# A change to a kernel

A Trainium2 kernel in raw Bass. Each change is traced through the code before it is run; then its result is given, and at the end why.

## The inputs

From the reference program:

~~~python
kernel_name = 'mk_decoder_postln_d2_seqx_r8_329c3f'
~~~

The reference program's inputs, by name, type and shape:

~~~text
x: float32 [32, 128, 128]
ctx_1024: float32 [32, 120, 128]
mask_1x1xSxS2_fk1: float32 [1, 1, 128, 120]
mask_Bx1xSxS2_ff0: float32 [32, 1, 128, 120]
L0_attn_Wq: float32 [128, 128]
L0_attn_Wk: float32 [128, 128]
L0_attn_Wv: float32 [128, 128]
L0_attn_Wc: float32 [128, 128]
L0_attn_terrace_mix: float32 [64]
L0_attn_index_decays: float32 [16, 64]
L0_attn_mega_decays: float32 [16]
L0_xattn_Wq: float32 [128, 128]
L0_xattn_bq: float32 [128]
L0_xattn_Wk: float32 [128, 128]
L0_xattn_bk: float32 [128]
L0_xattn_Wv: float32 [128, 128]
L0_xattn_bv: float32 [128]
L0_xattn_Wo: float32 [128, 128]
L0_xattn_bo: float32 [128]
L0_ffn_router_w: float32 [128, 8]
L0_ffn_w1: float32 [8, 128, 352]
L0_ffn_v1: float32 [8, 128, 352]
L0_ffn_w2: float32 [8, 352, 128]
L0_ffn_bias: float32 [128]
L1_attn_w_qkv: float32 [384, 128]
L1_attn_w_conv1: float32 [128]
L1_xattn_wq: float32 [128, 16, 8]
L1_xattn_wk: float32 [128, 16, 8]
L1_xattn_wv: float32 [128, 16, 8]
L1_xattn_wo: float32 [16, 8, 128]
L1_ffn_weight: float8_e4m3fn [128, 128]
L1_ffn_weight_scale: float32 []
L1_ffn_bias: float32 [128]
~~~

## The kernel

This version passes the check below. Parts that the changes do not touch are left out, as marked.

~~~python
from contextlib import ExitStack
import numpy as np
import concourse.bass as bass
from concourse import mybir
ALU = mybir.AluOpType
ACT = mybir.ActivationFunctionType
AX = mybir.AxisListType
F32 = mybir.dt.float32
F16 = mybir.dt.float16
I32 = mybir.dt.int32
U8 = mybir.dt.uint8
NSEQ, S, D, S2 = 32, 128, 128, 120
H, DH, SEG = 16, 8, 64
NB = 4
NG = NSEQ // NB
NJ, NQ = 4, 4
TERM = 32
NE, FF = 8, 352
CH = [(e, q, min(128, FF - 128 * q)) for e in range(NE) for q in range(3)]
POSITIONS = [("A", 0), ("A", 1), ("A", 2), ("A", 3), ("E", 0), ("E", 1), ("B", 0), ("E", 2), ("B", 1), ("E", 3),
             ("B", 2), ("B", 3)]
# ... lines 22 to 28 stand in the diff
    CHUNKS_AT[_at] = _c
assert len(CHUNKS_AT) == len(CH)
AGENT_PE = {(0, 2): (1,), (0, 3): (2,), (1, 0): (3,), (1, 1): (4,), (1, 3): (5,), (2, 0): (6,), (2, 1): (7,),
            (2, 2): (8,), (3, 0): (9,), (3, 1): (10,), (3, 2): (11,)}
AGENT_DVE = {(0, 3): (2,), (1, 0): (3,), (1, 1): (4,), (1, 2): ("softmax c",), (1, 3): (5,), (2, 0): (6,),
             (2, 1): (7,), (2, 2): (8,), (2, 3): ("softmax n",), (3, 0): (9,), (3, 1): (10,), (3, 2): (11,)}
# ... lines 35 to 41 stand in the diff
        return
    eng.wait_ge(sem, value)
def turn_of(i):
    if not isinstance(i, int):
        return True, True, STEPS * i - 2 * NB, 4
    ab, e = 0 <= i < NG, E_LATE <= i < NG + E_LATE
    before = 2 * NB * min(i, NG) + NB * max(0, i - E_LATE)
    return ab, e, before, before % STEPS
def slot_at(i, p):
    if p < 0:
        return slot_at(i - 1, p + STEPS) if not isinstance(i, int) or i > 0 else None
    ab, e, before, mod = turn_of(i)
    here = {"A": ab, "B": ab, "E": e}
    st, b = POSITIONS[p]
    if not here[st]:
        return None
    rank = sum(here[s] for s, _ in POSITIONS[:p])
    return st, b, (i - E_LATE if st == "E" else i), before + rank, (mod + rank) % STEPS
def others_of(i):
    if not isinstance(i, int):
        return i - 1, i - 2, i - 3
    return [i - late if 0 <= i - late < NG else None for late in (1, 2, 3)]
def program(eng, step):
    for i in range(3):
        for p in range(STEPS):
            step(i, p)
    with eng.Fori(3, NG) as i:
        for p in range(STEPS):
            step(i, p)
    for i in range(NG, LAST + 1):
        for p in range(STEPS if i < LAST else TAIL):
            step(i, p)
def decoder(nc, x_d, ctx_d, mask0_d, mask1_d, w_d, bias_d, terrace_d, decay_d, mega_d, rw_d, w1_d, v1_d,
            w2_d, conv_d, w8_d, wscale_d, ident_d, causal_d, block_d, lower_d, out_d):
    with ExitStack() as ctx:
        def sb(name, shape, dt=F32):
            return ctx.enter_context(nc.sbuf_tensor(name, shape, dt))
        def ps(name):
            return ctx.enter_context(nc.psum_tensor(name, [128, 512], F32))
        def sem(name):
            return ctx.enter_context(nc.semaphore(name))
        pS = [ps("pS0"), ps("pS1")]
        pT = ps("pT")
# ... lines 85 to 87 left out
        ident = sb("ident", [128, 128])
        ident16 = sb("ident16", [128, 128], F16)
        causal = sb("causal", [128, 128])
        block_diag = sb("block_diag", [128, 128])
        lower = sb("lower", [128, NE * NE + NE])
# ... lines 93 to 95 left out
        mask0 = sb("mask0", [128, S2])
        mix = sb("mix", [128, 4])
        decay = sb("decay", [SEG, H])
        mega = sb("mega", [SEG, H])
        rw = sb("rw", [128, NE])
        w1h, w1l = sb("w1h", [128, NE, FF], F16), sb("w1l", [128, NE, FF], F16)
        v1h, v1l = sb("v1h", [128, NE, FF], F16), sb("v1l", [128, NE, FF], F16)
        w2 = sb("w2", [128, NE, 3, 128])
        conv = sb("conv", [128, 1])
        u_col = sb("u_col", [128, 1])
        w8raw = sb("w8raw", [128, 128], U8)
# ... lines 107 to 109 left out
        wscale = sb("wscale", [128, 1])
# ... lines 111 to 125 left out
        qT32 = sb("qT32", [128, DEEP, SEG])
        v32 = sb("v32", [128, DEEP, 128])
        vh = sb("vh", [128, DEEP, H, DH + 1], F16)
        vl = sb("vl", [128, DEEP, H, DH + 1], F16)
# ... lines 130 to 139 stand in the diff
        carry_w = sb("carry_w", [SEG, H])
        carry_h = sb("carry_h", [SEG, H], F16)
        carry_l = sb("carry_l", [SEG, H], F16)
        yo = sb("yo", [128, 2, 128])
        pcs = sb("pcs", [SEG, H])
        vp = sb("vp", [SEG, 128])
# ... lines 146 to 154 left out
        gT32 = sb("gT32", [128, NB, 128])
        gTh, gTl = sb("gTh", [128, NB * 128], F16), sb("gTl", [128, NB * 128], F16)
# ... lines 157 to 165 stand in the diff
        gmv = {s: sb(f"gmv{s}", [128, NB, 2]) for s in "CDF"}
        gve = {s: sb(f"gve{s}", [128, NB]) for s in "CDF"}
# ... lines 168 to 171 left out
        dstat = sb("dstat", [NB, 4])
        fq = sb("fq", [128, 3, NB, 128])
# ... lines 174 to 179 stand in the diff
        s_xT, s_xT_ev = sem("s_xT"), sem("s_xT_ev")
        s_proj, s_proj_ev, s_qT_ev = sem("s_proj"), sem("s_proj_ev"), sem("s_qT_ev")
        s_hi, s_split, s_vhi, s_vsplit = sem("s_hi"), sem("s_split"), sem("s_vhi"), sem("s_vsplit")
        s_splitT, s_splitT_ev = sem("s_splitT"), sem("s_splitT_ev")
        s_score, s_max, s_shift, s_exp = (sem(n) for n in ("s_score", "s_max", "s_shift", "s_exp"))
        s_PT, s_PTh, s_PTl, s_pv = sem("s_PT"), sem("s_PTh"), sem("s_PTl"), sem("s_pv")
        s_pch, s_pcl = sem("s_pch"), sem("s_pcl")
        s_rz, s_rzt, s_yo = sem("s_rz"), sem("s_rzt"), sem("s_yo")
        s_rl, s_rlh, s_rll, s_pcs, s_vp, s_kv, s_kvm, s_lin, s_lin_ev = (sem(n) for n in (
            "s_rl", "s_rlh", "s_rll", "s_pcs", "s_vp", "s_kv", "s_kvm", "s_lin", "s_lin_ev"))
        s_y = sem("s_y")
        s_yT, s_yT_ev, s_proj_out = sem("s_yT"), sem("s_yT_ev"), sem("s_proj_out")
        s_res, s_resb, s_st, s_mv, s_ve, s_rstd = (sem(n) for n in ("s_res", "s_resb", "s_st", "s_mv", "s_ve", "s_rstd"))
        s_ln = {"A": sem("s_lnA"), "B": sem("s_lnB"), "E": sem("s_lnE")}
        s_gT, s_gT_ev, s_gTl = sem("s_gT"), sem("s_gT_ev"), sem("s_gTl")
        s_rt, s_rt_dve, s_rt_exp = sem("s_rt"), sem("s_rt_dve"), sem("s_rt_exp")
        s_gate, s_val, s_gelu, s_h, s_y2, s_yw, s_acc = (sem(n) for n in (
            "s_gate", "s_val", "s_gelu", "s_h", "s_y2", "s_yw", "s_acc"))
        s_gst, s_gmv, s_gve, s_grs, s_gln = ({s: sem(f"s_{n}{s}") for s in "CDF"}
                                             for n in ("gst", "gmv", "gve", "grs", "gln"))
        s_dpe, s_ddve, s_dact = sem("s_dpe"), sem("s_ddve"), sem("s_dact")
        s_fpe, s_fdve, s_fact = sem("s_fpe"), sem("s_fdve"), sem("s_fact")
        block = ctx.enter_context(nc.Block())
        def mw(st):
            return S if st == "A" else S2
# ... lines 205 to 208 left out
        DPE, DDVE, DACT = 11, 18, 4
        FDVE = 13
        @block.sync
        def _(sp):
            def load_x(n):
                reach(sp, s_ln["A"], NB * n)
                sp.dma_start(x0[:], x_d[bass.ds(n * NB, NB)].rearrange("b t d -> t b d")).then_inc(s_x, 16)
            def load_ctxB(n):
                reach(sp, s_ln["B"], NB * n)
                sp.dma_start(ctxB[0:S2], ctx_d[bass.ds(n * NB, NB)].rearrange("b t d -> t b d")).then_inc(s_ctxB, 16)
            def load_E(n):
                reach(sp, s_ln["E"], NB * n)
                sp.dma_start(ctxE[0:S2], ctx_d[bass.ds(n * NB, NB)].rearrange("b t d -> t b d")).then_inc(s_ctxE, 16)
                sp.dma_start(mask1[:], mask1_d[bass.ds(n * NB, NB)].rearrange("b o t m -> t (b o) m")).then_inc(s_mask1, 16)
# ... lines 223 to 269 stand in the diff
                if st == "A":
                    pe.wait_ge(s_x, (n + 1) * 16)
                elif st == "B":
                    pe.wait_ge(s_ln["A"], n * NB + (b + 1))
                    pe.wait_ge(s_ctxB, (n + 1) * 16)
                else:
                    pe.wait_ge(s_gln["D"], n * NB + (b + 1))
                    pe.wait_ge(s_ctxE, (n + 1) * 16)
                reach(pe, s_splitT_ev, k)
                last = pe.transpose(pM[:, 0:128], x_of[st][:, b, :], ident[:])
                if st != "A":
                    last = pe.transpose(pM[:, 128:256], (ctxB if st == "B" else ctxE)[:, b, :], ident[:])
                last.then_inc(s_xT, 1)
# ... lines 283 to 308 left out
            def scores(slot, j):
                st, b, n, k, u = slot
                if j == 0:
                    pe.wait_ge(s_splitT_ev, k + 1)
                reach(pe, s_max, 4 * k + (j - 1))
                r0 = TERM * j
                for g in range(NQ):
                    last = pe.matmul(pS[j % 2][:, 128 * g:128 * g + mw(st)], splitT[r0:r0 + 24, u % 2, 0, g, :],
                                     splitT[r0:r0 + 24, u % 2, 1, g, 0:mw(st)], start=True, stop=True)
                last.then_inc(s_score, 1)
            def probs_T(slot, j):
                st, b, n, k, u = slot
                pe.wait_ge(s_exp, 4 * k + (j + 1))
                reach(pe, s_PTl, 4 * k + j)
                for g in range(NQ):
                    last = pe.transpose(pT[0:mw(st), 128 * g:128 * g + 128], P[:, u % PBUF, j, g, 0:mw(st)], ident[:])
                last.then_inc(s_PT, 1)
            def values(slot):
                st, b, n, k, u = slot
                pe.wait_ge(s_PTl, 4 * k + 4)
                pe.wait_ge(s_vsplit, k + 1)
# ... lines 330 to 336 stand in the diff
                last.then_inc(s_pv, 1)
            def back_pcs(slot):
                st, b, n, k, u = slot
                if st != "A":
                    return
                pe.wait_ge(s_rll, n * NB + (b + 1))
                pe.wait_ge(s_pcl, n * NB + (b + 1))
                pe.wait_ge(s_yo, k + 1)
                for h in range(H):
                    x = NQ * (h % NJ) + h // NJ
                    hi, lo = (t[:, b % 2, x:x + 2, :].rearrange("p x c -> p (x c)") for t in (pch, pcl))
# ... lines 348 to 351 left out
            def back_kv(slot):
# ... lines 353 to 357 left out
                pe.matmul(pO[SEG:128, 128:128 + H], ones[0:SEG, 0:SEG], pcs[:], start=True, stop=True).then_inc(s_kv, 1)
            def back_lin(slot):
# ... lines 360 to 363 left out
                pe.matmul(pO[SEG:128, 0:128], qT32[:, u % DEEP, :], kvm[:], start=True, stop=True).then_inc(s_lin, 1)
            def back_yT(slot):
                st, b, n, k, u = slot
                pe.wait_ge(s_yo, k + 1)
                if st == "A":
                    pe.wait_ge(s_y, n * NB + (b + 1))
                pe.transpose(pO[:, 0:128], yo[:, u % 2, :], ident[:]).then_inc(s_yT, 1)
            def back_out(slot):
                st, b, n, k, u = slot
                pe.wait_ge(s_yT_ev, k + 1)
                pe.matmul(pO[:, 0:128], yT[:], w[:, wbase[st] + WO, :], start=True, stop=True).then_inc(s_proj_out, 1)
            def ffn_xT(n):
                pe.wait_ge(s_ln["B"], NB * (n + 1))
                for b in range(NB):
                    last = pe.transpose(pA[:, 128 * b:128 * b + 128], xb[:, b, :], ident[:])
# ... lines 379 to 384 stand in the diff
            def ffn_out(n, c):
                e, q, m = CH[c]
                pe.wait_ge(s_h, n * len(CH) + (c + 1))
                if q == 0:
                    if e == 0:
                        pe.wait_ge(s_rt_dve, RTD * n + 1)
                    else:
                        pe.wait_ge(s_yw, NE * n + e)
                for b in range(NB):
                    last = pe.matmul(pY[:, 128 * b:128 * b + 128], Hh[0:m, c % 2, 128 * b:128 * b + 128],
# ... lines 395 to 397 left out
            def ffn_chunk(n, c):
                e, q, m = CH[c]
                for bank, hi, lo, done, free in ((pA, w1h, w1l, s_gate, s_gelu), (pB, v1h, v1l, s_val, s_h)):
                    if c == 0:
                        pe.wait_ge(s_gT_ev, 2 * n + 2)
# ... lines 403 to 408 stand in the diff
                    pe.matmul(bank[0:m, :], hi[:, e, fs], gTh[:], start=True, stop=False)
                    pe.matmul(bank[0:m, :], hi[:, e, fs], gTl[:], start=False, stop=False)
                    pe.matmul(bank[0:m, :], lo[:, e, fs], gTh[:], start=False, stop=True).then_inc(done, 1)
                if c >= 1:
                    ffn_out(n, c - 1)
            def agent(n, part):
# ... lines 415 to 420 left out
                if part == 1:
                    pe.wait_ge(s_gln["C"], NB * (n + 1))
                    for b in range(NB):
# ... lines 424 to 431 stand in the diff
                    pe.wait_ge(s_ddve, DDVE * n + needs[part])
                if part == 2:
                    each(col, lambda b: dT[:, b, :], lambda b: u_col[:])
                elif part == 3:
                    each(col, lambda b: xc[:, b, :], lambda b: dcol[:, 0, b:b + 1])
                elif part == 4:
                    pe.matmul(pY[0:NB, 0:128], dcol[:, 1, :], w[:, 13, :], start=True, stop=True).then_inc(s_dpe, 1)
                elif part == 5:
                    pe.matmul(pY[:, 0:NB], drow[:, 1, :], ident[0:NB, 0:NB], start=True, stop=True).then_inc(s_dpe, 1)
# ... lines 441 to 444 left out
                elif part == 8:
                    pe.transpose(pY[0:NB, 0:128], dcol[:, 4, :], ident[:]).then_inc(s_dpe, 1)
                elif part == 9:
                    pe.matmul(pY[:, 0:NB], drow[:, 3, :], ident[0:NB, 0:NB], start=True, stop=True).then_inc(s_dpe, 1)
                elif part == 10:
                    each(col, lambda b: xc[:, b, :], lambda b: dcol[:, 5, b:b + 1])
                elif part == 11:
                    each(lambda b: pB[:, 128 * b:128 * b + 128],
                         lambda b: dcol[:, 6, b:b + 1].to_broadcast([128, 128]), lambda b: w[:, 15, :])
            def fp8_xT(n):
                pe.wait_ge(s_fdve, FDVE * n + 8)
# ... lines 456 to 463 stand in the diff
            def between(i, p, place):
                nC, nD, nF = others_of(i)
                at = (p, place)
                if nD is not None:
                    if at == (0, 0):
                        ffn_out(nD, len(CH) - 1)
                    if at in AGENT_PE:
# ... lines 471 to 480 stand in the diff
                    if at == (5, 0):
                        ffn_router(nC)
# ... lines 483 to 493 stand in the diff
                    scores(g, 1)
                if b: back_pcs(b)
                if v: probs_T(v, 1)
                between(i, p, 1)
                if b: back_kv(b)
                if f: front_proj(f)
                if v: probs_T(v, 2)
# ... lines 501 to 514 stand in the diff
            act.activation(mega[:], mega[:], ACT.Exp, scale=float(SEG)).then_inc(s_setup_act, 1)
            act.activation(ident16[:], ident[:], ACT.Copy).then_inc(s_setup_act, 1)
            def front_xT(slot):
                st, b, n, k, u = slot
                act.wait_ge(s_xT, k + 1)
                reach(act, s_proj, k)
                width = 1 if st == "A" else 2
                act.activation(xcT[:, 0:width, :], pM[:, 0:128 * width].rearrange("p (a c) -> p a c", a=width),
                               ACT.Copy).then_inc(s_xT_ev, 1)
            def front_proj(slot):
# ... lines 525 to 531 left out
                act.activation(v32[:, u % DEEP, :], pM[:, 256:384], ACT.Copy).then_inc(s_proj_ev, 1)
                if st == "A":
                    act.activation(qT32[:, u % DEEP, :], pM[:, 384:448], ACT.Copy).then_inc(s_qT_ev, 1)
# ... lines 535 to 540 left out
            def exp(slot):
                st, b, n, k, u = slot
                for j in range(NJ):
                    act.wait_ge(s_shift, 4 * k + (j + 1))
                    t = P[:, u % PBUF, j, :, 0:mw(st)]
                    act.activation(t, t, ACT.Exp).then_inc(s_exp, 1)
            def probs_hi(slot, j):
# ... lines 548 to 555 stand in the diff
                if st != "A":
                    return
                act.wait_ge(s_exp, 4 * k + 4)
                reach(act, s_pcs, n * NB + (b - 1))
                act.activation(pch[:, b % 2, 0:H, :], P[0:SEG, u % PBUF, :, :, 0:SEG].rearrange("p j g c -> p (j g) c"),
                               ACT.Copy).then_inc(s_pch, 1)
            def back_yT(slot):
                st, b, n, k, u = slot
                act.wait_ge(s_yT, k + 1)
                act.activation(yT[:], pO[:, 0:128], ACT.Copy).then_inc(s_yT_ev, 1)
            def ffn_xT(n):
                act.wait_ge(s_gT, n + 1)
                act.activation(gT32[:].rearrange("p b c -> p (b c)"), pA[:], ACT.Copy).then_inc(s_gT_ev, 1)
                act.activation(gTh[:], pA[:], ACT.Copy).then_inc(s_gT_ev, 1)
# ... lines 570 to 572 left out
            def ffn_chunk(n, c):
# ... lines 574 to 577 left out
                act.activation(G[0:m, c % 2, :], pA[0:m, :], ACT.Gelu).then_inc(s_gelu, 1)
            def agent_xT(n):
                act.wait_ge(s_dpe, DPE * n + 1)
                act.activation(dT[:].rearrange("p b c -> p (b c)"), pA[:], ACT.Copy).then_inc(s_dact, 1)
            def agent_token(n):
                act.wait_ge(s_ddve, DDVE * n + 2)
                act.activation(dcol[:, 7, :], dcol[:, 7, :], ACT.Exp).then_inc(s_dact, 1)
            def agent_exp(n, dve_step, row, stat):
                act.wait_ge(s_ddve, DDVE * n + dve_step)
                act.activation(drow[:, row, :], pY[0:NB, 0:128], ACT.Exp, bias=dstat[:, stat:stat + 1],
                               accum_out=dstat[:, stat + 1:stat + 2]).then_inc(s_dact, 1)
            def fp8_xT(n):
                act.wait_ge(s_fpe, 2 * n + 1)
                act.activation(f16T[:].rearrange("p b c -> p (b c)"), pA[:], ACT.Copy).then_inc(s_fact, 1)
            def between(i, p, place):
                nC, nD, nF = others_of(i)
                at = (p, place)
                if nD is not None:
                    for part in AGENT_PE.get(at, ()):
                        if part == 1: agent_xT(nD)
# ... lines 598 to 604 stand in the diff
                        ffn_xT(nC)
                    if at == (5, 0):
                        ffn_router(nC)
# ... lines 608 to 614 stand in the diff
                between(i, p, 0)
                if v: probs_hi(v, 1)
                between(i, p, 1)
                if f: front_proj(f)
# ... lines 619 to 625 stand in the diff
            m16 = pM[:].bitcast(F16)
            program(act, step)
        @block.gpsimd
        def _(pool):
            for t in (ctxB, ctxE, split, vl, pch, pcl):
                pool.memset(t[:], 0.0)
            pool.memset(vh[:], 1.0)
# ... lines 633 to 643 stand in the diff
                return pool.tensor_scalar(out, in_, 1.0, 1.0, ALU.mult, ALU.mult)
            def front_split(slot):
                st, b, n, k, u = slot
                pool.wait_ge(s_proj_ev, 2 * k + 2)
                reach(pool, s_splitT, k - 1)
# ... lines 649 to 654 left out
                halves(t[:, 1, :, 2, :], qk[:, 1]).then_inc(s_hi, 1)
                halves(vh[:, u % DEEP, :, 0:DH], v).then_inc(s_vhi, 1)
                pool.wait_ge(s_hi, k + 1)
                pool.tensor_tensor(t[:, 0, :, 2, :], qk[:, 0], t[:, 0, :, 0, :], ALU.subtract)
                pool.tensor_tensor(t[:, 1, :, 1, :], qk[:, 1], t[:, 1, :, 0, :], ALU.subtract).then_inc(s_split, 1)
# ... lines 660 to 662 left out
            def shift(slot, j):
# ... lines 664 to 666 left out
                pool.tensor_tensor(t, t, smax[:, u % PBUF, j, :].unsqueeze(2).to_broadcast([128, NQ, mw(st)]),
                                   ALU.subtract).then_inc(s_shift, 1)
            def carry_lo(slot):
# ... lines 670 to 673 left out
                pool.tensor_tensor(pcl[:, b % 2, 0:H, :],
                                   P[0:SEG, u % PBUF, :, :, 0:SEG].rearrange("p j g c -> p (j g) c"),
                                   pch[:, b % 2, 0:H, :], ALU.subtract).then_inc(s_pcl, 1)
            def back_rstd(slot):
                st, b, n, k, u = slot
                pool.wait_ge(s_ve, k + 1)
                pool.tensor_tensor(rstd[:, u % 2:u % 2 + 1], ve[:, u % 2:u % 2 + 1], half[:, 0:1], ALU.pow)\
                    .then_inc(s_rstd, 1)
# ... lines 682 to 687 stand in the diff
                    .then_inc(s_gTl, 1)
                reach(pool, s_gln["D"], NB * n)
                pool.tensor_tensor(acc[:], xb[:], bias[:, 4, :].unsqueeze(1).to_broadcast([128, NB, 128]), ALU.add)\
                    .then_inc(s_acc, 1)
            def ffn_add(n, e):
                pool.wait_ge(s_acc, (NE + 1) * n + (e + 1))
                pool.wait_ge(s_yw, NE * n + (e + 1))
                pool.tensor_tensor(acc[:], acc[:], yw[:, e % 2], ALU.add).then_inc(s_acc, 1)
# ... lines 696 to 708 stand in the diff
                        ffn_start(nC)
                    c = CHUNKS_AT.get(at, 0)
# ... lines 711 to 717 stand in the diff
                    shift(g, 1)
                between(i, p, 1)
                if f: front_split(f)
                between(i, p, 2)
                if g:
# ... lines 723 to 729 stand in the diff
        def _(dve):
            def carry_dve(c):
                dve.memset(idle[:, c:c + 1], 0.0)
            done_setup = [0]
            def step(ins):
                done_setup[0] += 1
# ... lines 736 to 742 stand in the diff
                dve.tensor_scalar(w[:, a, :], w[:, a, :], rs8, None, ALU.mult)
            dve.tensor_scalar(bias[:, 0, :], bias[:, 0, :], rs8, None, ALU.mult)
            step(dve.tensor_scalar(mask0[:], mask0[:], NEG, None, ALU.mult))
            step(dve.tensor_scalar(mix[:, 1:2], mix[:, 1:2], 1.0, None, ALU.add))
            step(dve.reciprocal(mix[:, 2:3], mix[:, 1:2]))
            step(dve.tensor_scalar(mix[:, 3:4], mix[:, 2:3], -1.0, 1.0, ALU.mult, ALU.add))
            step(dve.tensor_scalar(mega[:], mega[:], 0.0, 2.0, ALU.max, ALU.min))
            step(dve.tensor_scalar(mega[:], mega[:], 0.0, None, ALU.mult))
# ... lines 751 to 764 left out
            def front_proj(slot):
# ... lines 766 to 769 left out
                reach(dve, s_proj_out, k - DEEP + 1)
                dve.tensor_tensor(qk32[:, u % DEEP].rearrange("p a c -> p (a c)"), pM[:, 0:256],
                                  bias[:, 0:2, :].rearrange("p a c -> p (a c)"), ALU.add).then_inc(s_proj_ev, 1)
                dve.tensor_tensor(v32[:, u % DEEP, :], pM[:, 256:384], bias[:, 2, :], ALU.add).then_inc(s_proj_ev, 1)
            def scores(slot, j):
                st, b, n, k, u = slot
                m = mw(st)
                dve.wait_ge(s_score, 4 * k + (j + 1))
                if j == 0:
                    reach(dve, s_proj_out, k - PBUF + 1)
                if st == "E" and j == 0:
                    dve.wait_ge(s_mask1, (n + 1) * 16)
                carry_dve(j % 2)
                mask = {"A": causal[:], "B": mask0[:], "E": mask1[:, b, :]}[st]
                for g in range(NQ):
                    last = dve.tensor_tensor_reduce(P[:, u % PBUF, j, g, 0:m], pS[j % 2][:, 128 * g:128 * g + m], mask,
                                                    1.0, -3e38, ALU.add, ALU.max, smax[:, u % PBUF, j, g:g + 1])
                last.then_inc(s_max, 1)
            def probs_lo(slot, j):
# ... lines 789 to 797 stand in the diff
                st, b, n, k, u = slot
                i = u % 2
                na = n * NB + (b + 1)
                dve.wait_ge(s_pv, k + 1)
                dve.reciprocal(rz[:, i, :], oview()[:, :, DH]).then_inc(s_rz, 1)
                dve.wait_ge(s_rz, k + 1)
                if st == "A":
                    dve.tensor_tensor(carry_w[:], rz[0:SEG, i, :], decay[:], ALU.mult).then_inc(s_rl, 1)
                    dve.wait_ge(s_rl, na)
                    dve.tensor_scalar(rz[:, i, :], rz[:, i, :], mix[:, 2:3], None, ALU.mult).then_inc(s_rzt, 1)
# ... lines 808 to 812 left out
                if st == "A":
                    dve.wait_ge(s_rlh, na)
                    dve.tensor_tensor(carry_l[:], carry_w[:], carry_h[:], ALU.subtract).then_inc(s_rll, 1)
            def back_vp(slot):
# ... lines 817 to 820 left out
                dve.tensor_tensor(vp[:].rearrange("p (h d) -> p h d", h=H),
                                  v32[0:SEG, u % DEEP, :].rearrange("p (h d) -> p h d", h=H),
                                  pO[0:SEG, 0:H].unsqueeze(2).to_broadcast([SEG, H, DH]), ALU.mult).then_inc(s_vp, 1)
                dve.tensor_copy(pcs[:], pO[0:SEG, 0:H]).then_inc(s_vp, 1)
            def back_kvm(slot):
# ... lines 826 to 831 left out
                dve.tensor_tensor(kvm[:], pO[:, 0:128], block_diag[:], ALU.mult).then_inc(s_kvm, 1)
            def back_ylin(slot):
# ... lines 834 to 838 left out
                dve.reciprocal(rsum[SEG:128, :], rsum[SEG:128, :]).then_inc(s_lin_ev, 1)
# ... lines 840 to 851 left out
            def back_res(slot):
                st, b, n, k, u = slot
                i = u % 2
                dve.wait_ge(s_proj_out, k + 1)
                dve.tensor_tensor(res[:, i, :], pO[:, 0:128], x_of[st][:, b, :], ALU.add).then_inc(s_res, 1)
                dve.wait_ge(s_res, k + 1)
                if st == "B":
                    dve.tensor_tensor(res[:, i, :], res[:, i, :], bias[:, 3, :], ALU.add).then_inc(s_resb, 1)
                    dve.wait_ge(s_resb, n * NB + (b + 1))
                dve.bn_stats(st6[:, i, :], res[:, i, :]).then_inc(s_st, 1)
                dve.wait_ge(s_st, k + 1)
                carry_dve(2)
                dve.bn_aggr(mv[:, i, :], st6[:, i, :]).then_inc(s_mv, 1)
                dve.wait_ge(s_mv, k + 1)
                dve.tensor_scalar(ve[:, i:i + 1], mv[:, i, 1:2], EPS, None, ALU.add).then_inc(s_ve, 1)
            def last_norm(slot):
                st, b, n, k, u = slot
                i = u % 2
                dve.wait_ge(s_rstd, k + 1)
                if st == "B":
                    reach(dve, s_acc, (NE + 1) * (n - 1) + 1)
                    reach(dve, s_gT, n)
                dve.tensor_scalar(dst_of[st][:, b, :], res[:, i, :], mv[:, i, 0:1], rstd[:, i:i + 1],
                                  ALU.subtract, ALU.mult).then_inc(s_ln[st], 1)
            def group_stats(s, n, src):
                for b in range(NB):
                    dve.bn_stats(gst[s][:, b, :], src[:, b, :]).then_inc(s_gst[s], 1)
# ... lines 879 to 884 left out
            def group_norm(s, n, src, dst):
                dve.wait_ge(s_grs[s], n + 1)
                for b in range(NB):
                    dve.tensor_scalar(dst[:, b, :], src[:, b, :], gmv[s][:, b, 0:1], grs[s][:, b:b + 1],
                                      ALU.subtract, ALU.mult).then_inc(s_gln[s], 1)
# ... lines 890 to 917 left out
            def ffn_weigh(n, e):
                dve.wait_ge(s_y2, n * len(CH) + 3 * (e + 1))
                if e >= 2:
                    dve.wait_ge(s_acc, (NE + 1) * n + e)
# ... lines 922 to 924 left out
            def ffn_chunk(n, c):
# ... lines 926 to 930 left out
                dve.tensor_tensor(Hh[0:m, c % 2, :], pB[0:m, :], G[0:m, c % 2, :], ALU.mult).then_inc(s_h, 1)
                if q == 0 and e >= 1:
                    ffn_weigh(n, e - 1)
            def agent(n, part):
                def step(number, ins):
                    ins.then_inc(s_ddve, 1)
                    dve.wait_ge(s_ddve, DDVE * n + number)
# ... lines 938 to 968 left out
                elif part == 11:
                    product(11)
                    for b in range(NB):
                        dve.scalar_tensor_tensor(out=acc[:, b, :], in0=pB[:, 128 * b:128 * b + 128],
                                                 scalar=dcol[:, 7, b:b + 1], in1=xc[:, b, :], op0=ALU.mult,
                                                 op1=ALU.add).then_inc(s_ddve, 1)
                    dve.wait_ge(s_ddve, DDVE * (n + 1))
                    group_stats("D", n, acc)
            def fp8_step(n, number, ins):
                ins.then_inc(s_fdve, 1)
                dve.wait_ge(s_fdve, FDVE * n + number)
# ... lines 980 to 993 left out
            def fp8_finish(n):
                dve.wait_ge(s_fpe, 2 * n + 2)
                for b in range(NB):
                    dve.scalar_tensor_tensor(out=facc[:, b, :], in0=pB[:, 128 * b:128 * b + 128],
                                             scalar=fsc[:, 3, b:b + 1], in1=bias[:, 5, :], op0=ALU.mult,
                                             op1=ALU.add).then_inc(s_fdve, 1)
                dve.wait_ge(s_fdve, FDVE * n + 12)
                fp8_step(n, 13, dve.tensor_tensor(facc[:], facc[:], xe[:], ALU.add))
                group_stats("F", n, facc)
            def between(i, p, place):
                nC, nD, nF = others_of(i)
                at = (p, place)
                if nD is not None:
                    if at == (0, 0):
                        ffn_weigh(nD, NE - 1)
                        dve.wait_ge(s_acc, (NE + 1) * (nD + 1))
                        group_stats("C", nD, acc)
                    if at == (0, 1):
                        group_norm("C", nD, acc, xc)
                    for part in AGENT_DVE.get(at, ()):
                        agent(nD, part)
# ... lines 1015 to 1027 stand in the diff
                    if at == (5, 0):
                        router_logits(nC)
                    if at == (5, 1):
                        router_gates(nC)
                    if at in CHUNKS_AT:
# ... lines 1033 to 1047 stand in the diff
                if v: probs_lo(v, 2)
# ... lines 1049 to 1059 stand in the diff
    from concourse.bass_utils import run_bass_kernel_spmd
    a = {k: np.ascontiguousarray(v) for k, v in inputs.items()}
    flat = lambda t: t.reshape(128, 128)
    l1 = a["L1_attn_w_qkv"]
    mats = [a["L0_attn_Wq"].T, a["L0_attn_Wk"].T, a["L0_attn_Wv"].T, a["L0_attn_Wc"].T,
            a["L0_xattn_Wq"], a["L0_xattn_Wk"], a["L0_xattn_Wv"], a["L0_xattn_Wo"],
            flat(a["L1_xattn_wq"]), flat(a["L1_xattn_wk"]), flat(a["L1_xattn_wv"]), flat(a["L1_xattn_wo"]),
            l1[0:128], l1[128:256].T, l1[256:384], l1[256:384].T]
    arrays = {
# ... lines 1069 to 1080 left out
        "lower": np.tile(np.concatenate([np.tril(np.ones((NE, NE)), -1).ravel(), NE - 1.0 - np.arange(NE)]), (128, 1))
# ... lines 1082 to 1093 left out
~~~

## The check

Each version is built for the chip and then run in the instruction-level simulator with its race detector on. The run must end, and the outputs must be finite and agree with the reference within bounds. A version can fail by a data race, a semaphore race, a deadlock, NaN or inf, wrong values, a read of memory that it has not written, or a refusal by the build. The simulator fills memory that was never written with NaN and refuses most reads of bytes that still belong to an earlier tile.

## Change 1, to the kernel above

~~~diff
--- before.py
+++ after.py
@@ -22,7 +22,7 @@
 STEPS = len(POSITIONS)
 E_LATE = 2
 LAST = NG + E_LATE
-TAIL = 5
+TAIL = 6
 CHUNKS_AT = {}
 for _c, _at in enumerate([(5, p) for p in (1, 2, 3)] +
                          [(s, p) for s in range(6, 12) for p in ((0, 1, 2, 3) if s % 2 == 0 else (1, 2, 3))]):
@@ -35,7 +35,7 @@
 NEG = -1000000000.0
 EPS = 1e-5
 DEEP = 6
-PBUF = 4
+PBUF = 3
 WQ, WK, WV, WO = range(4)
 def reach(eng, sem, value):
     if isinstance(value, int) and value <= 0:
@@ -130,10 +130,9 @@
         split = sb("split", [128, 2, 2, H, 4, DH], F16)
         splitT = sb("splitT", [128, 2, 2, NQ, 128], F16)
         P = sb("P", [128, PBUF, NJ, NQ, 128])
-        wtmp = P[:].rearrange("p i j g c -> p (i j g c)")[:, 0:2 * NE * FF].rearrange("p (a e f) -> p a e f", a=2, e=NE)
         smax = sb("smax", [128, PBUF, NJ, NQ])
-        PTh = sb("PTh", [128, NJ, NQ, 128], F16)
-        PTl = sb("PTl", [128, NJ, NQ, 128], F16)
+        PTh = sb("PTh", [128, 2, NJ, NQ, 128], F16)
+        PTl = sb("PTl", [128, 2, NJ, NQ, 128], F16)
         pch = sb("pch", [SEG, 2, H + 1, SEG], F16)
         pcl = sb("pcl", [SEG, 2, H + 1, SEG], F16)
         rz = sb("rz", [128, 2, H])
@@ -157,9 +156,10 @@
         rt = sb("rt", [128, 8, NB, NE])
         rt64 = sb("rt64", [128, 2, NB, NE, NE])
         rts = sb("rts", [128, 4, NB])
-        G = sb("G", [128, 2, 512])
-        Hh = sb("Hh", [128, 2, 512])
-        yw = sb("yw", [128, 2, NB, 128])
+        ffn_buf = sb("ffn_buf", [128, 3, 2, 512])
+        G, Hh = ffn_buf[:, 0], ffn_buf[:, 1]
+        yw = ffn_buf[:, 2].rearrange("p a (b c) -> p a b c", b=NB)
+        wtmp = ffn_buf[:].rearrange("p a b c -> p (a b c)")[:, 0:NE * FF].rearrange("p (e f) -> p e f", e=NE)
         acc = sb("acc", [128, NB, 128])
         facc = sb("facc", [128, NB, 128])
         gst = {s: sb(f"gst{s}", [128, NB, 6]) for s in "CDF"}
@@ -174,6 +174,7 @@
         fsc = sb("fsc", [128, 4, NB])
         f16T = sb("f16T", [128, NB, 128], F16)
         s_const = sem("s_const")
+        s_wtmp, s_ffn_w, s_ffn_split = sem("s_wtmp"), sem("s_ffn_w"), sem("s_ffn_split")
         s_w = sem("s_w")
         s_setup_dve, s_setup_act, s_setup_pe, s_setup_pool = (sem(f"s_setup_{n}") for n in ("dve", "act", "pe", "pool"))
         s_x, s_ctxB, s_ctxE, s_mask1, s_out = sem("s_x"), sem("s_ctxB"), sem("s_ctxE"), sem("s_mask1"), sem("s_out")
@@ -223,47 +224,52 @@
             def store(n):
                 sp.wait_ge(s_gln["F"], NB * n + NB)
                 sp.dma_start(out_d[bass.ds(n * NB, NB)].rearrange("b t d -> t b d"), yout[:]).then_inc(s_out, 16)
-            reach(sp, s_setup_pool, 1)
-            sp.dma_start(w[:], w_d.rearrange("m p c -> p m c")).then_inc(s_w, 16)
+            sp.dma_start(w[:, 0:4, :], w_d[0:4].rearrange("m p c -> p m c")).then_inc(s_w, 16)
+            load_x(0)
             for dst, src in (
-                (ident[:], ident_d), (causal[:], causal_d), (block_diag[:], block_d), (lower[:], lower_d),
+                (ident[:], ident_d), (causal[:], causal_d), (mix[0:SEG, 0:1], terrace_d), (mix[SEG:128, 0:1], terrace_d),
+                (decay[:], decay_d), (mega[:], mega_d.partition_broadcast(SEG)), (mask0[:], mask0_d[0, 0]),
                 (bias[:].rearrange("p m c -> p (m c)"), bias_d.partition_broadcast(128)),
-                (mask0[:], mask0_d[0, 0]), (mix[0:SEG, 0:1], terrace_d), (mix[SEG:128, 0:1], terrace_d),
-                (decay[:], decay_d), (mega[:], mega_d.partition_broadcast(SEG)), (rw[:], rw_d), (conv[:], conv_d),
-                (w8raw[:], w8_d), (wscale[:], wscale_d.partition_broadcast(128)),
-                (wtmp[:, 0], w1_d.rearrange("e d f -> d e f")), (wtmp[:, 1], v1_d.rearrange("e d f -> d e f")),
+            ):
+                sp.dma_start(dst, src).then_inc(s_const, 16)
+            sp.dma_start(wtmp, w1_d.rearrange("e d f -> d e f")).then_inc(s_wtmp, 16)
+            for dst, src in (
                 (w2[:, :, 0, :], w2_d[:, 0:128, :].rearrange("e p d -> p e d")),
                 (w2[:, :, 1, :], w2_d[:, 128:256, :].rearrange("e p d -> p e d")),
                 (w2[0:96, :, 2, :], w2_d[:, 256:352, :].rearrange("e p d -> p e d")),
             ):
-                sp.dma_start(dst, src).then_inc(s_const, 16)
-            load_x(0)
-            for i in range(3):
+                sp.dma_start(dst, src).then_inc(s_ffn_w, 16)
+            sp.wait_ge(s_setup_pool, 1)
+            load_ctxB(0)
+            load_x(1)
+            sp.wait_ge(s_ffn_split, 4)
+            sp.dma_start(wtmp, v1_d.rearrange("e d f -> d e f")).then_inc(s_wtmp, 16)
+            for i in range(1, 3):
                 if i == E_LATE:
                     load_E(0)
                 load_ctxB(i)
                 load_x(i + 1)
             with sp.Fori(3, NG - 1) as i:
                 load_E(i - E_LATE)
+                load_ctxB(i)
                 store(i - 3)
-                load_ctxB(i)
                 load_x(i + 1)
             load_E(NG - 3)
+            load_ctxB(NG - 1)
             store(NG - 4)
-            load_ctxB(NG - 1)
             for i in range(NG, LAST + 1):
                 if i < LAST:
                     load_E(i - E_LATE)
                 store(i - 3)
             sp.wait_ge(s_out, 16 * NG)
-        n_const = 16 * 19
+        n_const = 16 * 14
         @block.tensor
         def _(pe):
             pe.wait_ge(s_const, n_const)
-            pe.wait_ge(s_w, 16)
+            pe.wait_ge(s_w, 32)
             pe.matmul(pY[:, 0:1], w[:, 12, :], conv[:], start=True, stop=True).then_inc(s_setup_pe, 1)
             pe.wait_ge(s_setup_dve, 13)
-            pe.wait_ge(s_setup_pool, 5)
+            pe.wait_ge(s_setup_pool, 1)
             m16 = pM[:].bitcast(F16)
             def front_xT(slot):
                 st, b, n, k, u = slot
@@ -330,7 +336,7 @@
                 reach(pe, s_res, k)
                 for h in range(H):
                     o = pO[:, (DH + 1) * h:(DH + 1) * (h + 1)]
-                    hi, lo = (t[0:mw(st), h % NJ, h // NJ, :] for t in (PTh, PTl))
+                    hi, lo = (t[0:mw(st), h % NJ, h // NJ, :] for t in (PTh[:, u % 2], PTl[:, u % 2]))
                     pe.matmul(o, hi, vh[0:mw(st), u % DEEP, h, :], start=True, stop=False)
                     pe.matmul(o, hi, vl[0:mw(st), u % DEEP, h, :], start=False, stop=False)
                     last = pe.matmul(o, lo, vh[0:mw(st), u % DEEP, h, :], start=False, stop=True)
@@ -379,6 +385,9 @@
                 last.then_inc(s_gT, 1)
             def ffn_router(n):
                 pe.wait_ge(s_gT_ev, 2 * n + 1)
+                if isinstance(n, int) and n == 0:
+                    pe.wait_ge(s_ffn_w, 16 * 3)
+                    pe.wait_ge(s_ffn_split, 8)
                 for b in range(NB):
                     last = pe.matmul(pY[:, NE * b:NE * b + NE], gT32[:, b, :], rw[:], start=True, stop=True)
                 last.then_inc(s_rt, 1)
@@ -403,6 +412,7 @@
                         pe.wait_ge(s_gTl, n + 1)
                         if bank is pB:
                             reach(pe, s_ddve, DDVE * n)
+                            reach(pe, s_fdve, FDVE * (n - 2) + 12)
                     else:
                         pe.wait_ge(free, n * len(CH) + c)
                     fs = slice(128 * q, 128 * q + m)
@@ -424,8 +434,6 @@
                         last = pe.transpose(pA[:, 128 * b:128 * b + 128], xc[:, b, :], ident[:])
                     last.then_inc(s_dpe, 1)
                     return
-                if part == 11:
-                    reach(pe, s_fdve, FDVE * (n - 1) + 12)
                 if part == 2:
                     pe.wait_ge(s_dact, DACT * n + 1)
                 else:
@@ -456,8 +464,10 @@
                 for b in range(NB):
                     last = pe.transpose(pA[:, 128 * b:128 * b + 128], fq[:, 2, b, :], ident[:])
                 last.then_inc(s_fpe, 1)
-            def fp8_product(n):
+            def fp8_product(n, after_agent):
                 pe.wait_ge(s_fact, n + 1)
+                if after_agent:
+                    pe.wait_ge(s_ddve, DDVE * (n + 2))
                 for b in range(NB):
                     last = pe.matmul(pB[:, 128 * b:128 * b + 128], f16T[:, b, :], w8[:], start=True, stop=True)
                 last.then_inc(s_fpe, 1)
@@ -471,10 +481,10 @@
                         for part in AGENT_PE[at]:
                             agent(nD, part)
                 if nF is not None:
-                    if at == (2, 3):
+                    if at == (4, 0):
                         fp8_xT(nF)
-                    if at == (3, 0):
-                        fp8_product(nF)
+                    if at == (4, 1):
+                        fp8_product(nF, nD is not None)
                 if nC is not None:
                     if at == (4, 3):
                         ffn_xT(nC)
@@ -483,11 +493,13 @@
                     if at in CHUNKS_AT:
                         ffn_chunk(nC, CHUNKS_AT[at])
             def step(i, p):
-                f, g, v, b = (slot_at(i, p - lag) for lag in (0, 1, 3, 4))
+                f, g, v, b, c = (slot_at(i, p - lag) for lag in (0, 1, 3, 4, 5))
+                if c: back_yT(c)
                 if g: scores_split(g)
+                if v: probs_T(v, 0)
+                if c: back_out(c)
+                if f: front_xT(f)
                 if b: values(b)
-                if v: probs_T(v, 0)
-                if f: front_xT(f)
                 between(i, p, 0)
                 if g:
                     scores(g, 0)
@@ -501,14 +513,18 @@
                 if b: back_lin(b)
                 if g: scores(g, 2)
                 between(i, p, 2)
-                if b: back_yT(b)
                 if g: scores(g, 3)
                 if v: probs_T(v, 3)
-                if b: back_out(b)
                 between(i, p, 3)
             program(pe, step)
         @block.scalar
         def _(act):
+            for dst, src in (
+                (w[:, 4:16, :], w_d[4:16].rearrange("m p c -> p m c")), (conv[:], conv_d),
+                (block_diag[:], block_d), (lower[:], lower_d), (rw[:], rw_d),
+                (w8raw[:], w8_d), (wscale[:], wscale_d.partition_broadcast(128)),
+            ):
+                act.dma_start(dst, src).then_inc(s_w if dst.shape == w[:, 4:16, :].shape else s_const, 16)
             act.wait_ge(s_const, n_const)
             act.activation(mix[:, 1:2], mix[:, 0:1], ACT.Exp, scale=-1.0).then_inc(s_setup_act, 1)
             act.activation(decay[:], decay[:], ACT.Exp).then_inc(s_setup_act, 1)
@@ -548,8 +564,8 @@
                 st, b, n, k, u = slot
                 act.wait_ge(s_PT, 4 * k + (j + 1))
                 if j == 0:
-                    reach(act, s_pv, k)
-                act.activation(PTh[0:mw(st), j, :, :], pT[0:mw(st), :].rearrange("p (g l) -> p g l", g=NQ), ACT.Copy)\
+                    reach(act, s_pv, k - 1)
+                act.activation(PTh[0:mw(st), u % 2, j, :, :], pT[0:mw(st), :].rearrange("p (g l) -> p g l", g=NQ), ACT.Copy)\
                     .then_inc(s_PTh, 1)
             def carry_hi(slot):
                 st, b, n, k, u = slot
@@ -598,7 +614,7 @@
                         if part == 2: agent_token(nD)
                         if part == 4: agent_exp(nD, 4, 0, 0)
                         if part == 8: agent_exp(nD, 10, 2, 2)
-                if nF is not None and at == (2, 3):
+                if nF is not None and at == (4, 0):
                     fp8_xT(nF)
                 if nC is not None:
                     if at == (4, 3):
@@ -608,7 +624,8 @@
                     if at in CHUNKS_AT:
                         ffn_chunk(nC, CHUNKS_AT[at])
             def step(i, p):
-                f, g, m, v, b = (slot_at(i, p - lag) for lag in (0, 1, 2, 3, 4))
+                f, g, m, v, c = (slot_at(i, p - lag) for lag in (0, 1, 2, 3, 5))
+                if c: back_yT(c)
                 if g: scores_split(g)
                 if v: probs_hi(v, 0)
                 if f: front_xT(f)
@@ -619,7 +636,6 @@
                 if v: probs_hi(v, 2)
                 if v: carry_hi(v)
                 between(i, p, 2)
-                if b: back_yT(b)
                 if v: probs_hi(v, 3)
                 between(i, p, 3)
                 if m: exp(m)
@@ -633,11 +649,6 @@
             pool.memset(half[:], -0.5)
             pool.memset(ones[:], 1.0).then_inc(s_setup_pool, 1)
             pool.wait_ge(s_const, n_const)
-            pool.tensor_copy(w1h[:], wtmp[:, 0]).then_inc(s_setup_pool, 1)
-            pool.tensor_copy(v1h[:], wtmp[:, 1]).then_inc(s_setup_pool, 1)
-            pool.wait_ge(s_setup_pool, 3)
-            pool.tensor_tensor(w1l[:], wtmp[:, 0], w1h[:], ALU.subtract).then_inc(s_setup_pool, 1)
-            pool.tensor_tensor(v1l[:], wtmp[:, 1], v1h[:], ALU.subtract).then_inc(s_setup_pool, 1)
             def carry_pool(c):
                 pool.tensor_tensor(idle_pool[:, c:c + 1], half[:, 0:1], half[:, 0:1], ALU.add)
             def halves(out, in_):
@@ -682,6 +693,13 @@
             def group_rstd(s, n):
                 pool.wait_ge(s_gve[s], n + 1)
                 pool.tensor_tensor(grs[s][:], gve[s][:], half[:], ALU.pow).then_inc(s_grs[s], 1)
+            def split_weights(hi, lo, a):
+                t = ffn_buf[:].rearrange("p a b c -> p (a b c)")[:, 0:NE * FF]
+                pool.wait_ge(s_wtmp, 16 * (a + 1))
+                flat = lambda w: w[:].rearrange("p e f -> p (e f)")
+                halves(flat(hi), t).then_inc(s_ffn_split, 2)
+                pool.wait_ge(s_ffn_split, 4 * a + 2)
+                pool.tensor_tensor(flat(lo), t, flat(hi), ALU.subtract).then_inc(s_ffn_split, 2)
             def ffn_start(n):
                 pool.wait_ge(s_gT_ev, 2 * n + 2)
                 pool.tensor_tensor(gTl[:], gT32[:].rearrange("p b c -> p (b c)"), gTh[:], ALU.subtract)\
@@ -696,13 +714,16 @@
             def between(i, p, place):
                 nC, nD, nF = others_of(i)
                 at = (p, place)
+                if isinstance(i, int) and i == 0 and place == 0:
+                    if p == 4: split_weights(w1h, w1l, 0)
+                    if p == 9: split_weights(v1h, v1l, 1)
                 if nD is not None:
                     if at == (0, 0):
                         ffn_add(nD, NE - 1)
                         group_rstd("C", nD)
                     if at == (3, 3):
                         group_rstd("D", nD)
-                if nF is not None and at == (3, 2):
+                if nF is not None and at == (4, 3):
                     group_rstd("F", nF)
                 if nC is not None:
                     if at == (4, 3):
@@ -711,7 +732,8 @@
                     if c > 0 and c % 3 == 0:
                         ffn_add(nC, c // 3 - 1)
             def step(i, p):
-                f, g, v, b = (slot_at(i, p - lag) for lag in (0, 1, 3, 4))
+                f, g, v, c = (slot_at(i, p - lag) for lag in (0, 1, 3, 5))
+                if c: back_rstd(c)
                 between(i, p, 0)
                 if g:
                     shift(g, 0)
@@ -723,7 +745,6 @@
                     shift(g, 2)
                     shift(g, 3)
                 if v: carry_lo(v)
-                if b: back_rstd(b)
                 between(i, p, 3)
             program(pool, step)
         @block.vector
@@ -736,7 +757,7 @@
                 ins.then_inc(s_setup_dve, 1)
                 dve.wait_ge(s_setup_dve, done_setup[0])
             dve.wait_ge(s_const, n_const)
-            dve.wait_ge(s_w, 16)
+            dve.wait_ge(s_w, 32)
             dve.wait_ge(s_setup_act, 4)
             rs8 = 1.0 / float(np.sqrt(DH))
             for a in (0, 4, 8):
@@ -789,9 +810,9 @@
                 st, b, n, k, u = slot
                 dve.wait_ge(s_PTh, 4 * k + (j + 1))
                 if j == 0:
-                    reach(dve, s_pv, k)
-                dve.tensor_tensor(PTl[0:mw(st), j, :, :], pT[0:mw(st), :].rearrange("p (g l) -> p g l", g=NQ),
-                                  PTh[0:mw(st), j, :, :], ALU.subtract).then_inc(s_PTl, 1)
+                    reach(dve, s_pv, k - 1)
+                dve.tensor_tensor(PTl[0:mw(st), u % 2, j, :, :], pT[0:mw(st), :].rearrange("p (g l) -> p g l", g=NQ),
+                                  PTh[0:mw(st), u % 2, j, :, :], ALU.subtract).then_inc(s_PTl, 1)
             def oview():
                 return pO[:, 0:H * (DH + 1)].rearrange("p (h d) -> p h d", h=H)
             def back_y(slot):
@@ -1015,13 +1036,13 @@
                     if at == (3, 3):
                         group_norm("D", nD, acc, xd)
                 if nF is not None:
-                    if at == (2, 1):
+                    if at == (3, 0):
                         fp8_scale(nF)
-                    if at == (2, 2):
+                    if at == (3, 1):
                         fp8_round(nF)
-                    if at == (3, 1):
+                    if at == (4, 2):
                         fp8_finish(nF)
-                    if at == (4, 0):
+                    if at == (5, 0):
                         reach(dve, s_out, 16 * nF)
                         group_norm("F", nF, facc, yout)
                 if nC is not None:
@@ -1033,15 +1054,15 @@
                         ffn_chunk(nC, CHUNKS_AT[at])
             def step(i, p):
                 f, g, v, b, c = (slot_at(i, p - lag) for lag in (0, 1, 3, 4, 5))
+                if v: probs_lo(v, 0)
+                if c: back_res(c)
                 if b: back_y(b)
-                if v: probs_lo(v, 0)
                 between(i, p, 0)
                 if g:
                     scores(g, 0)
                     scores(g, 1)
                 if b: back_vp(b)
                 if v: probs_lo(v, 1)
-                if c: last_norm(c)
                 between(i, p, 1)
                 if b: back_kvm(b)
                 if f: front_proj(f)
@@ -1049,11 +1070,11 @@
                 if b: back_ylin(b)
                 if g: scores(g, 2)
                 between(i, p, 2)
+                if c: last_norm(c)
                 if g: scores(g, 3)
                 if v: probs_lo(v, 3)
-                if b: back_res(b)
                 between(i, p, 3)
-            dve.wait_ge(s_setup_pool, 5)
+            dve.wait_ge(s_setup_pool, 1)
             program(dve, step)
 def kernel(**inputs):
     import concourse.bacc as bacc
~~~

### Trace

1. Hunks in order.
   - `TAIL` goes 5 to 6 and `PBUF` 4 to 3.
   - `wtmp` leaves `P`. `PTh`/`PTl` gain a factor of 2. `G`, `Hh`, `yw` and `wtmp` become views of `ffn_buf`. New semaphores are `s_wtmp`, `s_ffn_w` and `s_ffn_split`.
   - SP loads are reordered, `n_const` becomes 16*14, and part of the constants moves to the ACT queue. Waits on `s_w` become 32.
   - PE `values` takes `u % 2` of `PTh`/`PTl`. `ffn_router(0)` gains two waits, and the `s_fdve` wait moves from agent part 11 to `ffn_chunk`. fp8 work moves to later places.
   - `step` on PE, ACT, Pool and DVE: `back_yT`, `back_out`, `back_rstd` and `back_res` move from lag 4 to lag 5. `last_norm` stays at lag 5 but moves later in the step.
   - Pool weight splitting moves from setup into `between` of trip 0. Setup waits on `s_setup_pool` become 1.

2. Space. `P` loses one slot: 4*4*128*4 = 8192 bytes per partition. `PTh` and `PTl` each gain 4*4*128*2 = 4096, together 8192. `G`, `Hh` and `yw` were 4096 each, and `ffn_buf` is 3*2*512*4 = 12288. `smax` shrinks by 64 bytes. The total does not grow. `wtmp` needs 8*352 = 2816 of 3072 elements, so it fits.

3. Constants. Do the counts match? The SP list on `s_const` has ident, causal, mix twice, decay, mega, mask0 and bias: 8. The ACT list has conv, block_diag, lower, rw, w8raw and wscale: 6. That makes 14, matching `n_const = 16 * 14`. `w` arrives as planes 0:4 and 4:16, 16 each, and `wait_ge(s_w, 32)` wants both. The Trainium skill's DMA page says only the full increment means that data landed; each wait asks for the full sum, so no partial count can satisfy it.

4. Weights through `wtmp`. Pool waits `16 * (a + 1)` on `s_wtmp`. The second DMA is issued after `sp.wait_ge(s_ffn_split, 4)`, and that count is complete only after the subtract of the first split (2 + 2). The first 16 on `s_wtmp` can therefore come only from the first DMA. `halves` is followed by `wait_ge(s_ffn_split, 4 * a + 2)` before `hi` is read. PE reads the halves after `wait_ge(s_ffn_split, 8)` in `ffn_router(0)`. This is ordered.

5. Removed setup waits. `ctxB` and `ctxE` are zeroed by Pool, and `sp.wait_ge(s_setup_pool, 1)` still precedes `load_ctxB(0)`. `x0` is not in the printed memset list, so its early load meets no memset there.

6. `PTh`/`PTl` with two slots. The writer of slot k waits `reach(act, s_pv, k - 1)`, so values of slots 0..k-2 are done, and k-2 is the previous user of that half. u runs modulo 12, which is even, so alternation holds for consecutive k. DVE's `probs_lo` carries the same `k - 1`. Closed.

7. `P` with three slots. u is modulo 12 and 3 divides 12, so slot k's previous user is k-3. The guard is in DVE `scores`: `if j == 0: reach(dve, s_proj_out, k - PBUF + 1)`. With `PBUF = 3` it asks for `s_proj_out >= k - 2`, that is, output projections of slots 0..k-3. The memory is safe, but can the count be reached given the new lag of `back_out`?

8. Schedule. In a full stretch with one slot per position, step p runs `scores` for slot p-1 = k, so DVE needs p-3 projections: slots 0..p-4. PE issues `back_out(c)` with lag 5, so by step p it has issued slots 0..p-5, which is p-4 of them. The missing one is issued at step p+1. In the earlier code the guard asked for slots 0..p-5, and `back_out` at lag 4 had issued those by the end of step p-1.

9. First trip in numbers, i = 0. `turn_of(0)` gives `ab` true, `e` false, before = 0, so positions 0..3 are A0..A3 with k = 0..3. Steps 1, 2 and 3 score k = 0, 1, 2; the guard values are -2, -1 and 0, and `reach` returns at once for them.
   At p = 4, g = `slot_at(0, 3)` has k = 3, and the guard is 3 - 3 + 1 = 1: DVE waits `s_proj_out >= 1`. At p = 4, c = `slot_at(0, -1)`, which is None for i = 0, so no `back_out` has run. The only printed increment is `.then_inc(s_proj_out, 1)` in `back_out`, whose first call is step 5 on PE.

10. Can PE get from step 4 to step 5 while DVE stands in `scores(k=3, 0)`? DVE's order in step 4 is `probs_lo(v, 0)`, `back_res(c)` (None), `back_y(b)`, `between`, then `scores(g, 0)`. v is k = 1, so the `s_PTl` count is 4 + 1 = 5 at that point. `probs_lo(v, 1)` comes after the scores.
   PE in step 4 passes `scores(g, 0)` (s_max 11) and `scores(g, 1)` (s_max 12, from k = 0..2). It later meets `probs_T(v, 2)`, which waits `reach(pe, s_PTl, 4 * k + j)` = 6. DVE has given 5. If PE somehow passed, `scores(g, 2)` would need `s_max >= 13`, incremented only by the blocked DVE `scores(3, 0)`. `back_kv` has left-out lines and is not needed for the argument.
   PE stops in step 4, never reaching `back_yT` or `back_out` of slot 0. DVE waits on PE and PE on DVE.

11. Could another engine break the cycle? ACT raises `s_PTh`, `s_exp` and others; Pool raises shifts. Neither touches `s_proj_out`, `s_PTl` or `s_max` in printed code. The cycle stands on every schedule.

12. Remaining places. The moved fp8 work needs nF, absent until trip 3, and the `TAIL` change concerns the last trip; both lie beyond step 4. `fp8_product` waiting `DDVE * (n + 2)` and the moved `s_fdve` wait are likewise unreached.

13. Weighing. The setup, weight and `PTh`/`PTl` changes close. The guard of `P` shrank with `PBUF` while the projection was postponed one step, so step 4 of the first trip needs a count only step 5 can give. The forecast is a hang between DVE and PE, certain and early, ahead of any fault in later trips.

Verdict before the run: it deadlocks (chance of passing: 3 in 100).

### Result

The version deadlocked.

~~~text
DeadlockException: Deadlock detected!
simulate(): machine quiescent with 41 timeline(s) still parked — deadlock:
  core 0 I-10758: parked on SemWait { wait: SyncWait { sync_type: semaphore, id: 126, ant_name: Some("s_max"), wait_mode: sem_ge_imm, wait_value: Some(13), wait_reg: None }, receive_overhead_ns: 35 }
  core 0 I-12321: parked on SemWait { wait: SyncWait { sync_type: semaphore, id: 150, ant_name: Some("s_proj_out"), wait_mode: sem_ge_imm, wait_value: Some(1), wait_reg: None }, receive_overhead_ns: 7 }
[cut]
~~~

## Trying a fix

Steps 9 and 10 found this. The line parked on `s_max` >= 13 is PE's `reach` in `scores(g, 2)` or an equal count for k = 3; the line on `s_proj_out` >= 1 is the guard of DVE `scores(3, 0)`. The message is cut after them. A repair needs a guard on the readers of `P`.

~~~diff
--- before.py
+++ after.py
@@ -798,5 +798,5 @@
                 dve.wait_ge(s_score, 4 * k + (j + 1))
                 if j == 0:
-                    reach(dve, s_proj_out, k - PBUF + 1)
+                    reach(dve, s_pv, k - PBUF + 1)
                 if st == "E" and j == 0:
                     dve.wait_ge(s_mask1, (n + 1) * 16)
@@ -821,4 +821,6 @@
                 na = n * NB + (b + 1)
                 dve.wait_ge(s_pv, k + 1)
+                if st == "A":
+                    dve.wait_ge(s_pcl, na)
                 dve.reciprocal(rz[:, i, :], oview()[:, :, DH]).then_inc(s_rz, 1)
                 dve.wait_ge(s_rz, k + 1)
~~~

`s_pv` for slot k-3 covers its shifts, exponentials and transposes, and PE issues those values before `scores(g, 0)` of the same step. The carries also read `P`; `back_y` now waits `s_pcl`, which Pool raises one step earlier, and it precedes DVE `scores`. That carry_lo waits for `s_pch` is likely, as its lines are left out. No space is added. The remaining risk is a fault in the later trips that the early hang hid. Chance of passing: 82 in 100.

The patched version passed the check.

The run confirms that the hang is gone and no hidden fault shows; the version was not run on a chip. The patch cures the fault and keeps all else. It also orders `back_y` of an A slot after `carry_lo`, which its reciprocal does not need. That `carry_lo` waits for `s_pch` was a guess. The 13 is not PE's: `probs_T(v, 2)` at the latest stops PE before `scores(g, 2)`; it is likely Pool's `shift(g, 0)`, from left-out lines.

## Why change 1 failed

The deciding rule, from the code, is that a wait needs an increment which its issuing engine can reach while the waiting engine stands. Before the change, `PBUF` 4 and `back_out` at lag 4 kept it: the guard asked for projections through slot k - 4, issued by the end of the step before. The Trainium skill's page on debugging hangs lists unsatisfiable semaphore waits as a cause, so a chip would hang too.

The trace in hindsight. Steps 8 to 10 decided it, and they hold: guard k - 2, `back_out` first in step 5, PE held in step 4. Step 10 names PE's `s_PTl` wait, which the printed message lines do not show. The step set `back_kv` aside for its left-out lines, and rightly needed none of them. PE may already stand there, since `back_kv` reads `pcs`, which DVE writes in `back_vp` after the blocked `scores(g, 0)`. The pass agrees with the closings of steps 2 to 6 on space, the weight split and `PTh`/`PTl`, since the patched version leaves those lines alone. The trace did not take up which readers of `P` a narrower guard has to cover: `carry_lo` on Pool is one that `s_pv` of its slot does not cover.

To carry over. When a buffer ring is shortened and a later stage is delayed by a step in the same change, recompute for the first reuse of a slot which step issues the semaphore that the guard awaits, and whether the issuing engine can reach that step while the guard blocks.
